# A change to a kernel

A Trainium2 kernel in raw Bass. Each change is traced through the code before it is run; then its result is given, and at the end why.

## The inputs

From the reference program:

~~~python
kernel_name = 'mk_prb_d4_jaxref_r8_775e81'
~~~

The reference program's inputs, by name, type and shape:

~~~text
L0_attn_inputs: float32 [16, 256, 128]
L0_attn_W_in: float32 [128, 512]
L0_attn_K_conv: float32 [4, 1, 256]
L0_attn_b_conv: float32 [256]
L0_attn_W_x: float32 [128, 96]
L0_attn_W_dt: float32 [64, 256]
L0_attn_b_dt: float32 [256]
L0_attn_A_log: float32 [256, 16]
L0_attn_D: float32 [256]
L0_attn_W_out: float32 [256, 128]
L0_attn_b_out: float32 [128]
L0_ffn_norm_weight: float32 [128]
L0_ffn_router_weight: float32 [16, 128]
L0_ffn_router_bias: float32 [16]
L0_ffn_fc1_weight: float32 [12, 512, 128]
L0_ffn_fc1_bias: float32 [12, 512]
L0_ffn_fc2_weight: float32 [12, 128, 512]
L0_ffn_fc2_bias: float32 [12, 128]
L0_ffn_constant_vectors: float32 [2, 128]
L1_attn_Wq: float32 [128, 128]
L1_attn_bq: float32 [128]
L1_attn_Wk: float32 [128, 128]
L1_attn_bk: float32 [128]
L1_attn_Wv: float32 [128, 128]
L1_attn_bv: float32 [128]
L1_attn_Wo: float32 [128, 128]
L1_attn_bo: float32 [128]
L1_ffn_w1: float32 [8, 352, 128]
L1_ffn_w2: float32 [8, 128, 352]
L1_ffn_w3: float32 [8, 352, 128]
L1_ffn_new_w1: float32 [1, 352, 128]
L1_ffn_new_w2: float32 [1, 128, 352]
L1_ffn_new_w3: float32 [1, 352, 128]
L1_ffn_gate_weight: float32 [8, 128]
L1_ffn_new_gate_weight: float32 [1, 128]
L1_ffn_gate_bias: float32 [1]
L2_attn_w_qkv: float32 [128, 384]
L2_attn_b_qkv: float32 [384]
L2_attn_a_q: float32 [8, 16]
L2_attn_b_q: float32 [16, 8]
L2_attn_a_v: float32 [8, 16]
L2_attn_b_v: float32 [16, 8]
L2_attn_w_proj: float32 [128, 128]
L2_attn_b_proj: float32 [128]
L2_ffn_ln_g: float32 [128]
L2_ffn_ln_b: float32 [128]
L2_ffn_attn_w: float32 [128, 128]
L2_ffn_attn_b: float32 [128]
L2_ffn_gate_w: float32 [128, 8]
L2_ffn_w1: float32 [8, 128, 512]
L2_ffn_b1: float32 [8, 512]
L2_ffn_w2: float32 [8, 512, 128]
L2_ffn_b2: float32 [8, 128]
L2_ffn_next_w: float32 [128, 128]
L2_ffn_next_b: float32 [128]
L3_attn_ln_g: float32 [128]
L3_attn_ln_b: float32 [128]
L3_attn_W_in: float32 [128, 640]
L3_attn_b_in: float32 [640]
L3_attn_W_out: float32 [256, 128]
L3_attn_b_out: float32 [128]
L3_attn_gamma_q: float32 [128]
L3_attn_beta_q: float32 [128]
L3_attn_gamma_k: float32 [128]
L3_attn_beta_k: float32 [128]
L3_ffn_wg: float32 [128, 8]
L3_ffn_w1: float32 [8, 128, 512]
L3_ffn_b1: float32 [8, 512]
L3_ffn_w2: float32 [8, 512, 128]
L3_ffn_b2: float32 [8, 128]
~~~

## The kernel

This version passes the check below. Parts that the changes do not touch are left out, as marked.

~~~python
from collections import namedtuple
from contextlib import ExitStack, contextmanager
import concourse.bass as bass
from concourse import mybir
F32 = mybir.dt.float32
BF16 = mybir.dt.bfloat16
I32 = mybir.dt.int32
ALU = mybir.AluOpType
ACT = mybir.ActivationFunctionType
AX_X = mybir.AxisListType.X
P = 128
D = 128
BATCH, T = 16, 256
N = BATCH * T
NT = N // P
QT = T // P
# ... lines 17 to 20 left out
ROW, ID, WEIGHT, BLANKS = D + 2, D, D + 1, 4
TAKEN = -1e30
EXP_CENTRE = 2e-6
DI, DS, DTR, TAPS = 256, 16, 64, 4
DC = DI // P
E0, CAP0, F0, FIRST_MLP0 = 16, 512, 512, 4
# ... lines 27 to 32 left out
FC = F0 // P
# ... lines 34 to 36 left out
    def __init__(self, eng, sem, base=0):
        self.eng, self.sem, self.base, self.n = eng, sem, base, 0
# ... lines 39 to 43 left out
    def step(self, ins):
        self.add(ins)
        self.wait()
@contextmanager
def section(nc, title, *names):
    sems = [nc.alloc_semaphore(f"{title}_{n}") for n in names]
    with ExitStack() as ctx:
        def sb(name, shape, dt=F32):
            return ctx.enter_context(nc.sbuf_tensor(f"{title}_{name}", shape, dt))
# ... lines 53 to 55 left out
def rows(ap):
    return ap.rearrange("p a b -> p (a b)")
def setup(nc, g, t, x_in):
    with section(nc, "setup", "filled", "consts") as s, nc.Block() as block:
# ... lines 60 to 66 left out
        def _(pool):
            for b, v in ((g.ident, 0.0), (g.ident_b, 0.0), (g.ones_b, 1.0), (g.before, 0.0),
                         (g.ones_row, 1.0), (g.zeros, 0.0)):
                nc.gpsimd.memset(b[:], v).then_inc(s.filled, 1)
            nc.gpsimd.memset(g.blank[:], 0.0).then_inc(s.filled, 1)
            pool.wait_ge(s.filled, 7)
            nc.gpsimd.iota(g.blank[:, :, ID].bitcast(I32), pattern=[[0, BLANKS]], base=2 * N, channel_multiplier=0,
                           allow_small_or_imprecise_dtypes=True).then_inc(s.consts, 1)
            for b in (g.ident, g.ident_b):
                nc.gpsimd.affine_select(out=b[:], in_=b[:], compare_op=ALU.not_equal, fill=1.0, base=0,
                                        pattern=[[-1, P]], channel_multiplier=1).then_inc(s.consts, 1)
            nc.gpsimd.affine_select(out=g.before[:], in_=g.before[:], compare_op=ALU.is_ge, fill=1.0, base=0,
                                    pattern=[[-1, P]], channel_multiplier=1).then_inc(s.consts, 1)
            pool.wait_ge(s.consts, 4)
def mark_rows(nc, g, marked, k, w):
    nc.gpsimd.iota(g.xn_row[:, :, ID].bitcast(I32), pattern=[[P, NT]], base=k * N, channel_multiplier=1,
                   allow_small_or_imprecise_dtypes=True).then_inc(marked, 1)
    nc.gpsimd.tensor_copy(g.xn_row[:, :, WEIGHT], w).then_inc(marked, 1)
# ... lines 85 to 300 left out
def mamba_front(nc, g, t, u, gate_d, delta, bc_d, r, disp, ybuf, scattered, f):
    SHIFTS = ((1, 0), (0, -1), (2, 1), (3, 2))
    AT_COUNT, AT_SIGMOID = 3, 3
    CH = 512
# ... lines 305 to 316 stand in the diff
        b_dt = s.sb("b_dt", [P, DC])
        dtx = s.sb("dtx", [P, 2, CH])
        bc = s.sb("bc", [W, 2, CH])
        with ExitStack() as early:
            job = routing(nc, g, s, lambda name, shape, dt=F32: early.enter_context(
                nc.sbuf_tensor(f"route0_{name}", shape, dt)), t, "route0", E0, 2, CAP0, FIRST_MLP0, r, banks=(4, 5),
                scale=r.r2[:])
# ... lines 324 to 335 left out
        with nc.Block() as block:
            @block.sync
            def _(sp):
                for dst, src in ((w_dt_in, "m_w_dt_in"), (w_bc, "m_w_bc"), (w_dt, "m_w_dt"), (b_dt, "m_b_dt")):
                    sp.dma_start(dst[:], t[src]).then_inc(s.delta_in, 16)
# ... lines 341 to 351 stand in the diff
                for b in range(BATCH):
                    sp.wait_ge(s.gate_ready, b + 1)
# ... lines 354 to 356 left out
                for ch in range(BESIDE, NCH):
                    store_rows(ch)
# ... lines 359 to 375 stand in the diff
                    x = g.xn_t[:, cols(ch)]
                    if ch == 0:
                        pe.wait_ge(s.delta_in, 64)
                    elif ch == BESIDE + 1:
                        pe.wait_ge(s.act_done, BATCH)
                    else:
                        pe.wait_ge(s.dtx_done, before(ch) + 1)
                        pe.wait_ge(s.bc_done, before(ch) + 1)
                    nc.tensor.matmul(g.ps[:, dt_bank(ch), :], w_dt_in[:], x, start=True, stop=True)
                    nc.tensor.matmul(g.ps[0:W, bc_bank(ch), :], w_bc[:], x, start=True,
                                     stop=True).then_inc(s.dt_ready, 1)
# ... lines 387 to 396 left out
                for b in range(BATCH):
                    p, at = b % 2, b * T
# ... lines 399 to 424 left out
            def _(act):
# ... lines 426 to 428 left out
                def exponent(ch):
                    act.wait_ge(s.abs_done, ch + 1)
                    nc.scalar.activation(e[:, :, cols(ch)], e[:, :, cols(ch)], ACT.Exp,
                                         scale=-1.0).then_inc(s.exp_done, 1)
# ... lines 433 to 468 left out
            def _(dve):
                def take(ch):
# ... lines 471 to 474 left out
                    nc.vector.tensor_copy(dtx[:, ch % 2], g.ps[:, dt_bank(ch), :]).then_inc(s.dtx_done, 1)
                    nc.vector.tensor_copy(bc[:, ch % 2], g.ps[0:W, bc_bank(ch), :]).then_inc(s.bc_done, 1)
                def give(ch):
                    dve.wait_ge(s.z_ready, ch + 1)
# ... lines 479 to 481 left out
                    ins.then_inc(s.zb_done, 1)
                def finish(ch):
                    dve.wait_ge(s.ln_done, ch + 1)
# ... lines 485 to 497 stand in the diff
                take(BESIDE)
                take(BESIDE + 1)
# ... lines 500 to 509 left out
                finish(NCH - 1)
def mamba_scan(nc, g, t, u, gate_d, delta, bc_d, disp, ybuf, r, scattered, f):
    TT = 2 * T
    NB = N // TT
    NQ = NB * DS
    NU = NQ * DC
# ... lines 516 to 522 stand in the diff
    TURN, UP0, UP1, DOWN0, DOWN1 = 0, 2, 4, 6, 7
# ... lines 524 to 536 stand in the diff
        du = s.sb("du", [P, 2, DC, TT])
        b_rows = s.sb("b_rows", [P, HELD, TT])
        c_rows = s.sb("c_rows", [P, HELD, TT])
        hc = s.sb("hc", [P, RING, TT])
# ... lines 541 to 556 stand in the diff
        def first(ap):
            return ap.rearrange("p (k t) -> p k t", t=T)[:, :, 0]
        def inner(ap):
            return ap.rearrange("p (k t) -> p k t", t=T)[:, :, 1:T]
# ... lines 561 to 573 stand in the diff
                def load_gate(b):
                    if b >= 1:
                        sp.wait_ge(s.yg_ready, b * DC)
                    sp.dma_start(gate[:], gate_d[:, :, span(b)]).then_inc(s.gate_in, 16)
                def load_b(q):
                    if q >= NQ:
                        return
                    b, n = divmod(q, DS)
                    if q >= HELD:
                        sp.wait_ge(s.bu_made, (q - HELD + 1) * DC)
                    sp.dma_start(b_rows[:, q % HELD], bc_d[:, n, span(b)].to_broadcast([P, TT])).then_inc(b_in[q % HELD], 16)
                def load_c(q):
                    if q >= NQ:
                        return
                    b, n = divmod(q, DS)
                    if q >= HELD:
                        sp.wait_ge(s.hc_ready, (q - HELD + 1) * DC)
                    sp.dma_start(c_rows[:, q % HELD], bc_d[:, DS + n, span(b)].to_broadcast([P, TT])
                                 ).then_inc(c_in[q % HELD], 16)
                def load_weights(e):
                    if e >= 2:
# ... lines 595 to 608 stand in the diff
                load_gate(0)
                load_weights(0)
                load_weights(1)
                for q in range(NQ):
                    b, n = divmod(q, DS)
                    load_b(q + HELD)
# ... lines 615 to 630 stand in the diff
            def _(pool):
                nc.gpsimd.memset(exp_centre[:], EXP_CENTRE).then_inc(s.zeroed, 1)
# ... lines 633 to 649 stand in the diff
                    b, n = divmod(q, DS)
                    if n == 0:
                        pool.wait_ge(s.du_ready, (b + 1) * DC)
                    pool.wait_ge(b_in[q % HELD], (q // HELD + 1) * 16)
                    for c in range(DC):
                        i = q * DC + c
                        if i >= AHEAD:
                            pool.wait_ge(s.scan_done, i - AHEAD + 1)
                        nc.gpsimd.tensor_tensor(bu[:, i % AHEAD], b_rows[:, q % HELD], du[:, b % 2, c],
                                                ALU.mult).then_inc(s.bu_made, 1)
# ... lines 660 to 669 stand in the diff
                    if b >= 1:
# ... lines 671 to 674 left out
                def sum_states(i):
                    q, c = divmod(i, DC)
                    pe.wait_ge(s.hc_ready, i + 1)
                    nc.tensor.matmul(g.ps[:, Y_BANK[c], :], g.ident[:], hc[:, i % RING], start=False,
                                     stop=(q % DS == DS - 1)).then_inc(s.sum_done, 1)
                def project(b, k):
                    if k == 0:
# ... lines 682 to 694 stand in the diff
                        if e is None:
                            continue
                        pe.wait_ge(s.act_done, (e + 1) * FC)
                        i = 2 * half + part
                        out = g.ps[:, E1_BANK, i * D:(i + 1) * D]
                        for f in range(FC):
# ... lines 701 to 703 left out
                        if i == CT - 1:
                            ins.then_inc(s.y_ready, 1)
                    for half, offset in ((0, UP0), (1, UP1)):
# ... lines 707 to 709 left out
                        if half == 0 and part == 0:
                            pe.wait_ge(ew_in[e % 2], (e // 2 + 1) * 16)
                            pe.wait_ge(s.xt_ready, e + 1)
                        if half == 0 and part == 1 and e >= 1:
                            pe.wait_ge(s.y_out, e)
                        if half == 1:
                            pe.wait_ge(s.act_done, e * FC + part + 1)
                        f = 2 * half + part
                        nc.tensor.matmul(g.ps[:, (E0_BANK, E1_BANK)[part], :], ew[:, e % 2, f * P:(f + 1) * P], ext[:],
# ... lines 719 to 729 stand in the diff
                    b, n = divmod(q, DS)
# ... lines 731 to 737 left out
                    sum_states(2 * q)
# ... lines 739 to 744 stand in the diff
            @block.scalar
            def _(act):
                act.wait_ge(s.zeroed, 1)
                def decay(i):
                    q, c = divmod(i, DC)
                    b, n = divmod(q, DS)
                    if i >= RING:
                        act.wait_ge(s.hc_ready, i - RING + 1)
                    nc.scalar.copy(first(g.ps[:, DA + i % RING, :]), g.zeros[:, 0:2])
                    nc.scalar.activation(inner(g.ps[:, DA + i % RING, :]), inner(delta[:, c, span(b)]), ACT.Exp,
                                         scale=a_neg[:, c, n:n + 1], bias=exp_centre[:]).then_inc(s.da_ready, 1)
# ... lines 756 to 758 left out
                def expert(q):
                    e = phase(q, A_TURN)
                    if e is not None:
                        act.wait_ge(s.turned, e + 1)
                        if e >= 1:
                            act.wait_ge(s.h_ready, e * FC)
                        nc.scalar.copy(ext[:], g.ps[:, E0_BANK, :]).then_inc(s.xt_ready, 1)
                    for half, offset in ((0, A_UP0), (1, A_UP1)):
                        e = phase(q, offset)
                        if e is None:
                            continue
                        for f, at in ((2 * half, E0_BANK), (2 * half + 1, E1_BANK)):
                            act.wait_ge(s.h_ready, e * FC + f + 1)
                            if e >= 1 and f == 0:
                                act.wait_ge(s.y_ready, e)
# ... lines 774 to 789 stand in the diff
                for q in range(NQ):
                    b, n = divmod(q, DS)
                    decay(2 * q)
# ... lines 793 to 811 stand in the diff
                v = nc.vector
                def unit(i):
                    q, c = divmod(i, DC)
                    dve.wait_ge(s.da_ready, i + 1)
                    dve.wait_ge(s.bu_made, i + 1)
                    states = g.ps[:, DA + i % RING, :]
# ... lines 818 to 820 left out
                    if c == 0:
                        dve.wait_ge(c_in[q % HELD], (q // HELD + 1) * 16)
                    if i >= RING:
                        dve.wait_ge(s.sum_done, i - RING + 1)
                    v.tensor_tensor(hc[:, i % RING], states, c_rows[:, q % HELD], ALU.mult).then_inc(s.hc_ready, 1)
                def gated(b, c):
                    dve.wait_ge(s.sum_done, ((b + 1) * DS - 1) * DC + c + 1)
                    if c == 0:
                        dve.wait_ge(s.gate_in, (b + 1) * 16)
                        if b >= 1:
                            dve.wait_ge(s.o_ready, b * PIECES)
                    v.tensor_tensor(yg[:, c], g.ps[:, Y_BANK[c], :], gate[:, c], ALU.mult).then_inc(s.yg_ready, 1)
# ... lines 833 to 849 stand in the diff
                    if b >= 1 and n == 0:
                        gated(b - 1, 0)
# ... lines 852 to 870 stand in the diff
def scatter(nc, pool, done, src, disp, r, top, tiles=range(NT)):
    for i in tiles:
        for k in range(top):
            pool.indirect_dma_start(disp, bass.IndirectOffsetOnAxis(ap=r.scat_i[:, k, i:i + 1], axis=0),
# ... lines 875 to 880 stand in the diff
    biased = title in ("route0", "route1")
    bias = r.bias if title == "route0" else sb("bias", [P, E])
    rev = sb("rev", [P, E])
    lg = sb("lg", [P, NT, E])
    p = sb("p", [P, NT, E])
    tmp = sb("tmp", [P, NT, E])
# ... lines 887 to 890 left out
    rm = sb("rm", [P, K, NT])
# ... lines 892 to 896 left out
    slot = sb("slot", [P, K, NT])
    keep = sb("keep", [P, K, NT])
    scat = sb("scat", [P, K, NT])
# ... lines 900 to 907 left out
    token = sb("token", [P, NT])
    far = sb("far", [P, K, NT])
# ... lines 910 to 918 left out
        ch = chosen[:].rearrange("p t e -> p (t e)")
# ... lines 920 to 982 left out
    def vector_place(dve):
# ... lines 984 to 1013 left out
        else:
# ... lines 1015 to 1019 left out
            if first:
                kept = far
                c.step(v.scalar_tensor_tensor(out=far[:], in0=rm[:], scalar=float(E - first), in1=keep[:],
                                              op0=ALU.is_le, op1=ALU.mult))
            c.step(v.scalar_tensor_tensor(out=scat[:], in0=kept[:], scalar=-OUT_OF_RANGE, in1=slot[:],
# ... lines 1025 to 1042 stand in the diff
                c.step(v.tensor_scalar(val[:], val[:], 0.5, 0.5, ALU.mult, ALU.add))
            c.step(v.tensor_tensor(val[:], val[:], keep[:], ALU.mult))
            if K == 1:
                c.step(v.tensor_copy(r.w[:], val[:]))
            else:
                c.step(v.tensor_tensor(sm[:], val[:, 0, :], val[:, 1, :], ALU.add))
                c.step(v.scalar_tensor_tensor(out=sm[:], in0=sm[:], scalar=0.0, in1=sm[:],
# ... lines 1050 to 1055 stand in the diff
                       allow_small_or_imprecise_dtypes=True).then_inc(s.r_iota, 1)
        nc.gpsimd.iota(jot[:], pattern=[[1, TILES1]], base=0, channel_multiplier=0,
                       allow_small_or_imprecise_dtypes=True).then_inc(s.r_iota, 1)
        nc.gpsimd.iota(token[:], pattern=[[P, NT]], base=0, channel_multiplier=1,
                       allow_small_or_imprecise_dtypes=True).then_inc(s.r_iota, 1)
# ... lines 1061 to 1079 left out
def grouped(nc, g, s, sb, disp, ybuf, r, w13, w2):
# ... lines 1081 to 1088 left out
    x_in, stored = (s.x_in0, s.x_in1), (s.stored0, s.stored1)
    def load_tokens(sp, j):
        sp.dma_start(xin[:, j % 2, :], disp[j * P:(j + 1) * P, :]).then_inc(x_in[j % 2], 16)
# ... lines 1092 to 1105 left out
        def transpose(j):
            if j >= NJ:
                return
            pe.wait_ge(x_in[j % 2], (j // 2 + 1) * 16)
            if j >= 4:
                pe.wait_ge(s.y_out, j - 3)
            nc.tensor.transpose(g.ps[:, 4 * (j % 2), 0:P], xin[:, j % 2, :], g.ident[:]).then_inc(s.turned, 1)
# ... lines 1113 to 1218 left out
        r.rows_i = c.enter_context(nc.sbuf_tensor("rows1", [P, 2, NT], I32))
        r.scat_i = c.enter_context(nc.sbuf_tensor("places1", [P, 2, NT], I32))
        r.w = c.enter_context(nc.sbuf_tensor("w1", [P, 2, NT], F32))
        r.tile_e = c.enter_context(nc.sbuf_tensor("tile_e", [1, TILES1], I32))
        disp = nc.dram_tensor("disp1", (TILES1 * P, D), F32, kind="Internal").ap()
        ybuf = nc.dram_tensor("ybuf1", (TILES1 * P, D), F32, kind="Internal").ap()
# ... lines 1225 to 1227 left out
        r.scattered, r.weights_in = m.scattered, m.weights_in
# ... lines 1229 to 1248 left out
def layer3(nc, g, t, out):
    with ExitStack() as c:
        r = Names()
        r.rows_i = c.enter_context(nc.sbuf_tensor("rows3", [P, 1, NT], I32))
        r.scat_i = c.enter_context(nc.sbuf_tensor("places3", [P, 1, NT], I32))
        r.w = c.enter_context(nc.sbuf_tensor("w3", [P, 1, NT], F32))
        disp = nc.dram_tensor("disp3", (E3 * CAP3, ROW), F32, kind="Internal").ap()
        ybuf = nc.dram_tensor("ybuf3", (N, D), F32, kind="Internal").ap()
        r.r2 = c.enter_context(nc.sbuf_tensor("factor3", [P, NT], F32))
        r.row = None
        gated_and_experts(nc, g, t, out, disp, ybuf, r)
def gated_and_experts(nc, g, t, out, disp, ybuf, r):
    EC = EG // P
    STEPS = 4 * BATCH
    CUTS = ((0, 3), (3, 2))
    NC = E3 * len(CUTS)
    CT, WIDE = CAP3 // P, 3 * P
    W2, B1, B2, WN = FC * P, 2 * FC * P, 2 * FC * P + FC, 2 * FC * P + FC + D
    FIRST = 31
    HELD = 3
    GRP = 4
    NGRP = NT // GRP
# ... lines 1271 to 1288 left out
        ex_in, ew_in, stored = (s.ex_in0, s.ex_in1, s.ex_in2), (s.ew_in0, s.ew_in1), (s.stored0, s.stored1)
# ... lines 1290 to 1302 left out
        xs = s.sb("xs", [P, 4, QT, D])
# ... lines 1304 to 1311 left out
        at = s.sb("at", [P, QT, T])
        gt = s.sb("gt", [P, EC, T])
        exin = s.sb("exin", [P, HELD, CT, ROW])
        ext = s.sb("ext", [P, 2, WIDE])
        eht = s.sb("eht", [P, 2, FC, WIDE])
        eyo = s.sb("eyo", [P, 2, CUTS[0][1], D])
        gb = s.sb("gb", [P, NT, D])
        gathered = s.sems[len(ROUTE):len(ROUTE) + NGRP]
# ... lines 1320 to 1325 left out
        def combined_at(step):
            return [j for j in range(NGRP) if combine_step(j) == step]
# ... lines 1328 to 1330 left out
                def load_weights(e):
                    sp.wait_ge(s.y_out, 2 * e - 2)
                    sp.dma_start(ew[:, e % 2], t["f3_packed"][e]).then_inc(ew_in[e % 2], 16)
                def load_tokens(e):
                    if e >= HELD:
                        for p in range(2):
                            sp.wait_ge(stored[p], landed(p, e - HELD + 1))
                    sp.dma_start(exin[:, e % HELD], disp[e * CAP3:(e + 1) * CAP3, :].rearrange("(t p) d -> p t d", p=P)
                                 ).then_inc(ex_in[e % HELD], 16)
# ... lines 1340 to 1650 left out
                def combine(j):
                    dve.wait_ge(s.f_taken, (j + 1) * GRP // QT)
                    dve.wait_ge(gathered[j], 16)
                    for i in range(j * GRP, (j + 1) * GRP):
                        vv.scalar_tensor_tensor(out=g.x[:, i, :], in0=gb[:, i, :], scalar=r.w[:, 0, i:i + 1],
                                                in1=g.x[:, i, :], op0=ALU.mult, op1=ALU.add).then_inc(s.combined, 1)
# ... lines 1657 to 1682 left out
def projections(nc, g, s, sb, w, b, q_parts, k_parts, early_load):
    CH = 512
    NCH = N // CH
# ... lines 1686 to 1689 left out
    stored = (s.p_stored0, s.p_stored1, s.p_stored2, s.p_stored3)
    def sync(sp):
        for ch in range(NCH):
# ... lines 1693 to 1703 left out
        for ch in range(NCH - PB, NCH):
# ... lines 1705 to 1707 left out
        for ch in range(NCH):
# ... lines 1709 to 1737 left out
        for ch in range(NCH):
# ... lines 1739 to 1763 left out
        for ch in range(NCH):
# ... lines 1765 to 1772 left out
def attention(nc, g, title, prologue, project, wv, bv, wo, bo, q_parts, k_parts, causal, scale, moe=None, disp=None,
# ... lines 1774 to 1778 left out
    RING = 4
    BUFS = 4
    KR, KM = 48, 50
    HR = P // 2
    W = 3 * P if causal else 2 * T
    LOADS = 12 * 16
    OT0, OT1, BACK, TURN, VALUES, OUT = 2, 3, 4, 5, 6, 7
# ... lines 1786 to 1789 left out
    GRP = 4
    NGRP = NT // GRP
    NCH = N // 512
# ... lines 1793 to 1817 left out
        gathered = s.sems[:NGRP]
# ... lines 1819 to 1875 left out
            gb = s.sb("gb", [P, NT, D])
# ... lines 1877 to 2265 left out
    job.products, job.tensor, job.first, job.last = product, tensor, first, last
# ... lines 2267 to 2275 left out
def dense_experts(nc, g, s, sb, t):
    MB, RUN = 2, N // 2 // E2
    C = MB * RUN
    CT = C // P
# ... lines 2280 to 2293 left out
    xs = sb("xs", [P, E2, CT, D])
# ... lines 2295 to 2304 left out
    def load_weights(sp, e):
        sp.dma_start(w[:, e % 2], t["f2_packed"][e]).then_inc(w_in[e % 2], 16)
# ... lines 2307 to 2462 left out
    job.root, job.variance, job.factor = root, variance, factor
    return job
# ... lines 2465 to 2479 stand in the diff
        r.row = t["f0_norm"].to_broadcast([P, D])
        r.bias = l.enter_context(nc.sbuf_tensor("router_bias0", [P, E0], F32))
# ... lines 2482 to 2484 left out
        f.a_neg = l.enter_context(nc.sbuf_tensor("a_neg", [P, DC, DS], F32))
# ... lines 2486 to 2506 left out
def program(nc, t, out):
    with ExitStack() as ctx:
        def sb(name, shape, dt=F32):
            return ctx.enter_context(nc.sbuf_tensor(name, shape, dt))
        g = Names()
        g.ps = ctx.enter_context(nc.psum_tensor("banks", [P, 8, 512], F32))
        g.x = sb("x_tok", [P, NT, D])
        g.xn_row = sb("xn_tok", [P, NT, ROW])
        g.xn = g.xn_row[:, :, 0:D]
        g.xn_t = sb("xn_t", [P, N])
        g.ident = sb("ident", [P, P])
        g.ident_b = sb("ident_b", [P, P], BF16)
        g.ones_b = sb("ones_b", [P, P], BF16)
        g.before = sb("before", [P, P], BF16)
        g.ones_row = sb("ones_row", [1, P])
        g.zeros = sb("zeros", [P, 512])
# ... lines 2523 to 2533 left out
def layouts(i):
    import numpy as np
    def c(a):
        return np.ascontiguousarray(a)
# ... lines 2538 to 2552 left out
    def pack(w1, b1, w2, b2):
        w1, b1, w2, b2 = (np.asarray(a) for a in (w1, b1, w2, b2))
        e, _, f = w1.shape
        return c(np.concatenate([
            w1, w2.reshape(e, f // P, P, D).transpose(0, 2, 1, 3).reshape(e, P, -1),
            b1.reshape(e, f // P, P).transpose(0, 2, 1), np.broadcast_to(b2[:, None, :], (e, P, D))], axis=2))
    o["f0_norm_col"] = cols(i["L0_ffn_norm_weight"])
# ... lines 2560 to 2566 stand in the diff
                        for k in ("w1", "w2", "w3", "gate_weight"))
    o["f1_gate"] = c(gate.T)
    o["f1_gate_b"] = c(np.concatenate([np.zeros(E1 - 1, np.float32), np.asarray(i["L1_ffn_gate_bias"])])[None, :])
    o["f1_w13"] = c(np.concatenate([w1.transpose(2, 0, 1), w3.transpose(2, 0, 1)], axis=2))
# ... lines 2571 to 2623 left out
~~~

## The check

Each version is built for the chip and then run in the instruction-level simulator with its race detector on. The run must end, and the outputs must be finite and agree with the reference within bounds. A version can fail by a data race, a semaphore race, a deadlock, NaN or inf, wrong values, a read of memory that it has not written, or a refusal by the build. The simulator fills memory that was never written with NaN and refuses most reads of bytes that still belong to an earlier tile.

## Change 1, to the kernel above

~~~diff
--- before.py
+++ after.py
@@ -305,12 +305,12 @@
     NCH = N // CH
     W = 2 * DS
     FROM, BESIDE = 6, 5
-    NEAR = (E0 - FIRST_MLP0) * CAP0
     with section(nc, "front", *ROUTE, "xz_ready", "gate_ready", "gate_out0", "gate_out1", "act_done", "biased",
-                 "b_out_in", "near_in", "delta_in", "dt_ready", "dtx_done", "z_ready", "zb_done", "bc_done",
+                 "marked", "const_added", "b_out_in", "rows_set", "delta_in", "dt_ready", "dtx_done", "z_ready", "zb_done", "bc_done",
                  "bc_out0", "bc_out1", "abs_done", "exp_done", "ln_done", "delta_done", "neg_a") as s:
         gate = s.sb("gate", [P, 2, DC, T])
         b_out = s.sb("b_out", [P, D])
+        consts = s.sb("consts", [P, 2, D])
         w_dt_in = s.sb("w_dt_in", [P, P])
         w_bc = s.sb("w_bc", [P, W])
         w_dt = s.sb("w_dt", [P, DI])
@@ -341,11 +341,10 @@
                 sp.dma_start(b_out[:], t["m_b_out"].to_broadcast([P, D])).then_inc(s.b_out_in, 16)
                 for dst, src in ((f.a_neg, "m_a_log"), (f.d_col, "m_d"), (f.w_out, "m_w_out")):
                     sp.dma_start(dst[:], t[src]).then_inc(f.scan_in, 16)
-                for i in range(2):
-                    sp.dma_start(ybuf[NEAR + i:NEAR + i + 1, :], t["f0_const"][1 - i:2 - i, :]).then_inc(s.near_in, 16)
-                sp.dma_start(ybuf[NEAR + 2:NEAR + 2 + N, :].rearrange("(t p) d -> p t d", p=P),
-                             g.xn[:]).then_inc(s.near_in, 16)
-                sp.dma_start(ybuf[NEAR + 2 + N:NEAR + 3 + N, :], g.zeros[0:1, 0:D]).then_inc(s.near_in, 16)
+                sp.dma_start(consts[:], t["f0_const"].to_broadcast([P, 2, D])).then_inc(s.b_out_in, 16)
+                for k in range(2):
+                    sp.dma_start(ybuf[k * N:(k + 1) * N, :].rearrange("(t p) d -> p t d", p=P),
+                                 g.xn[:]).then_inc(s.rows_set, 16)
                 def store_rows(ch):
                     sp.wait_ge(s.bc_done, ch + 1)
                     sp.dma_start(bc_d[0, :, cols(ch)], bc[:, ch % 2]).then_inc(bc_out[ch % 2], 16)
@@ -359,17 +358,21 @@
                 for p in range(2):
                     sp.wait_ge(gate_out[p], BATCH // 2 * 16)
                     sp.wait_ge(bc_out[p], NCH // 2 * 16)
-                sp.wait_ge(s.near_in, 64)
+                sp.wait_ge(s.rows_set, 32)
             @block.gpsimd
             def _(pool):
                 job.gpsimd(pool)
+                mark_choice(nc, g, s.marked, 0)
+                pool.wait_ge(s.marked, 1)
                 pool.wait_ge(s.r_placed, 1)
                 for i in range(SCATTERED_IN_FRONT):
-                    if i < SCATTERED_IN_FRONT - NCH + 1:
-                        pool.wait_ge(s.act_done, min(BATCH, 3 + 5 * i // 8))
-                    else:
-                        pool.wait_ge(s.ln_done, i - (SCATTERED_IN_FRONT - NCH))
-                    scatter(nc, pool, scattered, g.xn, disp, r, 2, range(i, i + 1))
+                    pool.wait_ge(s.act_done, min(BATCH, 3 + i // 2))
+                    for n in (2 * i, 2 * i + 1):
+                        if n == NT:
+                            pool.wait_ge(scattered, NT * 16)
+                            mark_choice(nc, g, s.marked, 1)
+                            pool.wait_ge(s.marked, 2)
+                        scatter_choice(nc, pool, scattered, disp, g, r, n)
             @block.tensor
             def _(pe):
                 def chunk(ch):
@@ -485,13 +488,22 @@
                     d = delta[:, :, cols(ch)]
                     nc.vector.scalar_tensor_tensor(out=d, in0=d, scalar=0.0, in1=e[:, :, cols(ch)],
                                                    op0=ALU.max, op1=ALU.add).then_inc(s.delta_done, 1)
+                def add_consts(j, tiles):
+                    for i in tiles:
+                        nc.vector.scalar_tensor_tensor(out=g.x[:, i, :], in0=consts[:, j, :], scalar=r.const_w[:, j, i:i + 1],
+                                                       in1=g.x[:, i, :], op0=ALU.mult,
+                                                       op1=ALU.add).then_inc(s.const_added, 1)
                 job.vector(dve)
-                dve.wait_ge(s.b_out_in, 16)
+                dve.wait_ge(s.b_out_in, 32)
                 nc.vector.tensor_tensor(g.x[:], g.x[:], b_out[:, None, :].to_broadcast([P, NT, D]),
                                         ALU.add).then_inc(s.biased, 1)
+                dve.wait_ge(s.biased, 1)
                 dve.wait_ge(s.delta_in, 64)
                 take(0)
                 for ch in range(1, BESIDE):
+                    if ch == 3:
+                        dve.wait_ge(s.const_added, NT)
+                    add_consts((ch - 1) // 2, range((ch - 1) % 2 * NT // 2, ((ch - 1) % 2 + 1) * NT // 2))
                     give(ch - 1)
                     take(ch)
                 give(BESIDE - 1)
@@ -516,7 +528,7 @@
     DA, E0_BANK, BO, E1_BANK = 0, 4, 5, 7
     Y_BANK = (3, 6)
     PIECES = TT // P
-    RING, HELD, AHEAD = 3, 4, 6
+    RING, HELD, AHEAD, HELD_X = 3, 4, 6, 4
     NE, CT = E0 - FIRST_MLP0, CAP0 // P
     W2, B1, B2, WN = FC * P, 2 * FC * P, 2 * FC * P + FC, 2 * FC * P + FC + D
     FIRST, SPACING = NT - SCATTERED_IN_FRONT + 3, 6
@@ -524,13 +536,15 @@
     A_TURN, A_UP0, A_UP1 = 2, 4, 6
     GRP, SLOTS = 4, 4
     NGRP = NT // GRP
-    Q_GATHER = FIRST + SPACING * (NE - 1) + 11
-    Q_LAST = NQ - 3
-    names = [f"gathered{j}" for j in range(NGRP)]
+    RESULT = DOWN1 + 5
+    Q_LOAD = FIRST + SPACING * (NE - 1) + RESULT + 4
+    Q_WEIGH, EACH = Q_LOAD + 2, 3
+    JOINED = NB - 2
+    names = [f"rows_in{j}" for j in range(NGRP)]
     with section(nc, "scan", *names, "skip_made", "zeroed", "du_ready", "bu_made",
                  "da_ready", "scan_done", "hc_ready", "sum_done", "yg_ready", "o_ready", "o_taken",
-                 "gate_in", "b_in0", "b_in1", "b_in2", "b_in3", "c_in0", "c_in1", "c_in2", "c_in3", "ew_in0", "ew_in1", "ex_in0", "ex_in1", "turned", "xt_ready", "h_ready",
-                 "act_done", "y_ready", "y_out", "stored", "weighted0", "weighted1", "combined") as s:
+                 "gate_in", "b_in0", "b_in1", "b_in2", "b_in3", "c_in0", "c_in1", "c_in2", "c_in3", "ew_in0", "ew_in1", "ex_in0", "ex_in1", "ex_in2", "ex_in3", "turned", "xt_ready", "h_ready",
+                 "act_done", "y_ready", "y_out", "stored", "weighted", "joined", "x_taken") as s:
         a_neg, d_col, w_out = f.a_neg, f.d_col, f.w_out
         d_diag = s.sb("d_diag", [P, DC, P])
         exp_centre = s.sb("exp_centre", [P, 1])
@@ -541,16 +555,16 @@
         yg = s.sb("yg", [P, DC, TT])
         gate = s.sb("gate", [P, DC, TT])
         ew = s.sb("ew", [P, 2, WN])
-        exin = s.sb("exin", [P, 2, CT, D])
+        exin = s.sb("exin", [P, HELD_X, CT, ROW])
         ext = s.sb("ext", [P, CAP0])
         eht = s.sb("eht", [P, FC, CAP0])
         eyo = s.sb("eyo", [P, CT, D])
         free = g.xn_t[:].rearrange("p (k t) -> p k t", t=TT)
         bu = free[:, 0:AHEAD]
         gb = g.xn[:].rearrange("p (j k i) d -> p j k i d", j=SLOTS, k=2)
-        gathered = s.sems[:NGRP]
-        weighted, weighted_bank = (s.weighted0, s.weighted1), (E0_BANK, E1_BANK)
-        ew_in, ex_in = (s.ew_in0, s.ew_in1), (s.ex_in0, s.ex_in1)
+        rows_in = s.sems[:NGRP]
+        join_bank = (E0_BANK, E1_BANK)
+        ew_in, ex_in = (s.ew_in0, s.ew_in1), (s.ex_in0, s.ex_in1, s.ex_in2, s.ex_in3)
         b_in, c_in = (s.b_in0, s.b_in1, s.b_in2, s.b_in3), (s.c_in0, s.c_in1, s.c_in2, s.c_in3)
         def span(b):
             return slice(b * TT, (b + 1) * TT)
@@ -561,13 +575,12 @@
         def phase(q, offset):
             e, rest = divmod(q - FIRST - offset, SPACING)
             return e if rest == 0 and 0 <= e < NE else None
-        def due(q):
-            if q < Q_GATHER:
-                return 0
-            return min(2 * NT, -(-(q - Q_GATHER + 1) * 2 * NT // (Q_LAST - 4 - Q_GATHER)))
-        def combined_at(q):
-            return range(due(q - 3) // (2 * GRP), due(q - 2) // (2 * GRP)) if 0 <= q < NQ else range(0)
-        last_groups = range(due(NQ - 3) // (2 * GRP), NGRP)
+        def weighted_at(q):
+            j, rest = divmod(q - Q_WEIGH, EACH)
+            return (j, rest) if 0 <= j < NGRP and rest < 2 else None
+        def joined_at(q):
+            j, rest = divmod(q - Q_WEIGH - 3, EACH)
+            return j if rest == 0 and 0 <= j < JOINED else None
         with nc.Block() as block:
             @block.sync
             def _(sp):
@@ -595,14 +608,17 @@
                         sp.wait_ge(s.y_ready, e - 1)
                     sp.dma_start(ew[:, e % 2], t["f0_packed"][e]).then_inc(ew_in[e % 2], 16)
                 def load_tokens(e):
-                    if e >= 2:
-                        sp.wait_ge(s.turned, e - 1)
-                    sp.dma_start(exin[:, e % 2], disp[e * CAP0:(e + 1) * CAP0, :].rearrange("(t p) d -> p t d", p=P)
-                                 ).then_inc(ex_in[e % 2], 16)
-                def store_result(e):
-                    sp.wait_ge(s.y_out, e + 1)
-                    sp.dma_start(ybuf[e * CAP0:(e + 1) * CAP0, :].rearrange("(t p) d -> p t d", p=P),
-                                 eyo[:]).then_inc(s.stored, 16)
+                    if e >= HELD_X:
+                        sp.wait_ge(s.stored, (e - HELD_X + 1) * CT * 16)
+                    sp.dma_start(exin[:, e % HELD_X], disp[e * CAP0:(e + 1) * CAP0, :].rearrange("(t p) d -> p t d", p=P)
+                                 ).then_inc(ex_in[e % HELD_X], 16)
+                def load_rows(j):
+                    if j >= SLOTS:
+                        sp.wait_ge(s.joined, j - SLOTS + 1)
+                    for k in range(2):
+                        at = k * N + j * GRP * P
+                        sp.dma_start(gb[:, j % SLOTS, k], ybuf[at:at + GRP * P, :].rearrange("(t p) d -> p t d", p=P)
+                                     ).then_inc(rows_in[j], 16)
                 for q in range(HELD):
                     load_b(q)
                     load_c(q)
@@ -615,16 +631,21 @@
                     load_c(q + HELD)
                     if q == FIRST - 2:
                         sp.wait_ge(scattered, 2 * NT * 16)
-                        load_tokens(0)
-                        load_tokens(1)
-                    e = phase(q, TURN + 1)
+                        for e in range(HELD_X):
+                            load_tokens(e)
+                    e = phase(q, DOWN1 + 2)
                     if e is not None and e + 2 < NE:
-                        load_tokens(e + 2)
-                    e = phase(q, DOWN1 + 2)
-                    if e is not None:
-                        store_result(e)
-                        if e + 2 < NE:
-                            load_weights(e + 2)
+                        load_weights(e + 2)
+                    e = phase(q, RESULT + 4)
+                    if e is not None and e + HELD_X < NE:
+                        load_tokens(e + HELD_X)
+                    if q == Q_LOAD:
+                        sp.wait_ge(s.stored, NE * CT * 16)
+                        for j in range(SLOTS):
+                            load_rows(j)
+                    j = joined_at(q - 1)
+                    if j is not None and j + SLOTS < NGRP:
+                        load_rows(j + SLOTS)
                     if b >= 1 and n == 2:
                         load_gate(b)
             @block.gpsimd
@@ -633,17 +654,12 @@
                 def inputs(b, c):
                     nc.gpsimd.tensor_tensor(du[:, b % 2, c], delta[:, c, span(b)], u[:, c, span(b)],
                                             ALU.mult).then_inc(s.du_ready, 1)
-                def fetch(n):
-                    i, k = divmod(n, 2)
-                    j = i // GRP
-                    if n == 0:
-                        pool.wait_ge(s.stored, NE * 16)
-                    if n % (2 * GRP) == 0 and j >= SLOTS:
-                        for choice in range(2):
-                            pool.wait_ge(weighted[choice], j - SLOTS + 1)
-                    pool.indirect_dma_start(gb[:, j % SLOTS, k, i % GRP, :], None, ybuf,
-                                            bass.IndirectOffsetOnAxis(ap=r.rows_i[:, k, i:i + 1], axis=0),
-                                            bounds_check=ybuf.shape[0] - 1, oob_is_err=False).then_inc(gathered[j], 16)
+                def give_back(e, i):
+                    if i == 0:
+                        pool.wait_ge(s.y_out, e + 1)
+                    place = exin[:, e % HELD_X, i, ID:ID + 1].bitcast(I32)
+                    pool.indirect_dma_start(ybuf, bass.IndirectOffsetOnAxis(ap=place, axis=0), eyo[:, i, :], None,
+                                            bounds_check=ybuf.shape[0] - 1, oob_is_err=False).then_inc(s.stored, 16)
                 for c in range(DC):
                     inputs(0, c)
                 for q in range(NQ):
@@ -660,10 +676,12 @@
                     if n in (5, 9) and b + 1 < NB:
                         inputs(b + 1, (n - 5) // 4)
                     if q < NT - SCATTERED_IN_FRONT:
-                        i = SCATTERED_IN_FRONT + q
-                        scatter(nc, pool, scattered, g.xn, disp, r, 2, range(i, i + 1))
-                    for n in range(due(q - 1), due(q)):
-                        fetch(n)
+                        for m in range(2):
+                            scatter_choice(nc, pool, scattered, disp, g, r, 2 * (SCATTERED_IN_FRONT + q) + m)
+                    for i in range(CT):
+                        e = phase(q, RESULT + i)
+                        if e is not None:
+                            give_back(e, i)
             @block.tensor
             def _(pe):
                 def skip_term(b, c):
@@ -682,13 +700,30 @@
                         pe.wait_ge(s.yg_ready, (b + 1) * DC)
                         if b >= 1:
                             pe.wait_ge(s.o_taken, b)
-                        if b == NB - 1:
-                            pe.wait_ge(s.combined, 2 * NGRP)
+                        if b >= JOINED:
+                            pe.wait_ge(s.weighted, 2 * (b + 1))
                     out = g.ps[:, BO, k * D:(k + 1) * D]
                     for c in range(DC):
                         nc.tensor.matmul(out, yg[:, c, k * P:(k + 1) * P], w_out[:, c, :], start=(c == 0), stop=False)
-                    nc.tensor.matmul(out, g.ident[:], g.x[:, b * PIECES + k, :], start=False,
-                                     stop=True).then_inc(s.o_ready, 1)
+                    ins = nc.tensor.matmul(out, g.ident[:], g.x[:, b * PIECES + k, :], start=False, stop=(b < JOINED))
+                    if b >= JOINED:
+                        for m in range(2):
+                            ins = nc.tensor.matmul(out, g.ident[:], gb[:, b % SLOTS, m, k, :], start=False, stop=(m == 1))
+                    ins.then_inc(s.o_ready, 1)
+                def join(j):
+                    pe.wait_ge(s.weighted, 2 * (j + 1))
+                    pe.wait_ge(s.o_taken, j + 1)
+                    if j == 0:
+                        pe.wait_ge(s.y_out, NE)
+                        pe.wait_ge(s.act_done, NE * FC)
+                    if j >= 2:
+                        pe.wait_ge(s.x_taken, j - 1)
+                    out = g.ps[:, join_bank[j % 2], :]
+                    nc.tensor.matmul(out, g.ident[:], rows(g.x[:, j * GRP:(j + 1) * GRP, :]), start=True, stop=False)
+                    for m in range(2):
+                        ins = nc.tensor.matmul(out.rearrange("p (i d) -> p i d", d=D), g.ident[:], gb[:, j % SLOTS, m],
+                                               start=False, stop=(m == 1))
+                    ins.then_inc(s.joined, 1)
                 def expert(q, part):
                     for half, offset in ((0, DOWN0), (1, DOWN1)):
                         e = phase(q, offset)
@@ -719,11 +754,11 @@
                                          start=True, stop=True).then_inc(s.h_ready, 1)
                     e = phase(q, TURN)
                     if e is not None and part == 1:
-                        pe.wait_ge(ex_in[e % 2], (e // 2 + 1) * 16)
+                        pe.wait_ge(ex_in[e % HELD_X], (e // HELD_X + 1) * 16)
                         if e >= 1:
                             pe.wait_ge(s.act_done, e * FC)
                         for i in range(CT):
-                            ins = nc.tensor.transpose(g.ps[:, E0_BANK, i * P:(i + 1) * P], exin[:, e % 2, i, :],
+                            ins = nc.tensor.transpose(g.ps[:, E0_BANK, i * P:(i + 1) * P], exin[:, e % HELD_X, i, 0:D],
                                                       g.ident[:])
                         ins.then_inc(s.turned, 1)
                 for q in range(NQ):
@@ -739,6 +774,9 @@
                     if b >= 1 and 2 <= n < 2 + PIECES:
                         project(b - 1, n - 2)
                     expert(q, 1)
+                    j = joined_at(q)
+                    if j is not None:
+                        join(j)
                 sum_states(NU - 1)
                 for k in range(PIECES):
                     project(NB - 1, k)
@@ -774,16 +812,15 @@
                             nc.scalar.activation(eht[:, f, :], g.ps[:, at, :], ACT.Gelu,
                                                  bias=ew[:, e % 2, B1 + f:B1 + f + 1]).then_inc(s.act_done, 1)
                 def weigh(j, k):
-                    act.wait_ge(gathered[j], 2 * GRP * 16)
-                    if j == 0:
-                        act.wait_ge(s.y_out, NE)
-                    else:
-                        act.wait_ge(s.combined, 2 * (j - 1) + k + 1)
+                    if k == 0:
+                        act.wait_ge(rows_in[j], 2 * 16)
                     for i in range(GRP):
-                        ins = nc.scalar.activation(g.ps[:, weighted_bank[k], i * D:(i + 1) * D],
-                                                   gb[:, j % SLOTS, k, i, :], ACT.Copy,
-                                                   scale=r.w[:, k, j * GRP + i:j * GRP + i + 1])
-                    ins.then_inc(weighted[k], 1)
+                        row = gb[:, j % SLOTS, k, i, :]
+                        ins = nc.scalar.activation(row, row, ACT.Copy, scale=r.w[:, k, j * GRP + i:j * GRP + i + 1])
+                    ins.then_inc(s.weighted, 1)
+                def take_joined(j):
+                    act.wait_ge(s.joined, j + 1)
+                    nc.scalar.copy(rows(g.x[:, j * GRP:(j + 1) * GRP, :]), g.ps[:, join_bank[j % 2], :]).then_inc(s.x_taken, 1)
                 def skip_scale(c):
                     nc.scalar.activation(d_diag[:, c, :], g.ident[:], ACT.Copy,
                                          scale=d_col[:, c:c + 1]).then_inc(s.skip_made, 1)
@@ -793,19 +830,15 @@
                     if q == 0:
                         for c in range(DC):
                             skip_scale(c)
-                    for j in combined_at(q - 1):
-                        weigh(j, 1)
                     decay(2 * q + 1)
                     if b >= 1 and n == 2 + PIECES:
                         take_out(b - 1)
                     expert(q)
-                    for j in combined_at(q):
-                        weigh(j, 0)
-                for j in combined_at(NQ - 1):
-                    weigh(j, 1)
-                for j in last_groups:
-                    for k in range(2):
-                        weigh(j, k)
+                    if weighted_at(q):
+                        weigh(*weighted_at(q))
+                    j = joined_at(q - 1)
+                    if j is not None:
+                        take_joined(j)
                 take_out(NB - 1)
             @block.vector
             def _(dve):
@@ -833,17 +866,9 @@
                 def take_result(e):
                     dve.wait_ge(s.y_ready, e + 1)
                     if e >= 1:
-                        dve.wait_ge(s.stored, e * 16)
+                        dve.wait_ge(s.stored, e * CT * 16)
                     v.tensor_tensor(eyo[:], g.ps[:, E1_BANK, :].rearrange("p (t d) -> p t d", d=D),
                                     ew[:, e % 2, None, B2:B2 + D].to_broadcast([P, CT, D]), ALU.add).then_inc(s.y_out, 1)
-                def combine(j, k):
-                    dve.wait_ge(weighted[k], j + 1)
-                    n = 2 * j + k
-                    if n:
-                        dve.wait_ge(s.combined, n)
-                    dve.wait_ge(s.o_taken, min((j + 1) * GRP // PIECES, NB - 1))
-                    xs = rows(g.x[:, j * GRP:(j + 1) * GRP, :])
-                    v.tensor_tensor(xs, g.ps[:, weighted_bank[k], :], xs, ALU.add).then_inc(s.combined, 1)
                 for q in range(NQ):
                     b, n = divmod(q, DS)
                     unit(2 * q)
@@ -852,19 +877,9 @@
                     e = phase(q, DOWN1 + 1)
                     if e is not None:
                         take_result(e)
-                    for j in combined_at(q - 1):
-                        combine(j, 0)
                     unit(2 * q + 1)
                     if b >= 1 and n == 0:
                         gated(b - 1, 1)
-                    for j in combined_at(q - 1):
-                        combine(j, 1)
-                for j in combined_at(NQ - 1):
-                    for k in range(2):
-                        combine(j, k)
-                for j in last_groups:
-                    for k in range(2):
-                        combine(j, k)
                 for c in range(DC):
                     gated(NB - 1, c)
 SCATTERED_IN_FRONT = 28
@@ -875,6 +890,13 @@
                                     src[:, i, :], None, bounds_check=disp.shape[0] - 1,
                                     oob_is_err=False).then_inc(done, 16)
 ROUTE = ("r_in", "r_iota", "r_step", "r_shift", "r_exp", "r_chosen", "r_pos", "r_placed", "r_done")
+def mark_choice(nc, g, marked, k):
+    nc.gpsimd.iota(g.xn_row[:, :, ID].bitcast(I32), pattern=[[P, NT]], base=k * N, channel_multiplier=1,
+                   allow_small_or_imprecise_dtypes=True).then_inc(marked, 1)
+def scatter_choice(nc, pool, done, disp, g, r, n):
+    k, i = divmod(n, NT)
+    pool.indirect_dma_start(disp, bass.IndirectOffsetOnAxis(ap=r.scat_i[:, k, i:i + 1], axis=0), g.xn_row[:, i, :], None,
+                            bounds_check=disp.shape[0] - 1, oob_is_err=False).then_inc(done, 16)
 def routing(nc, g, s, sb, t, title, n_exp, top, cap, first, r, banks=(1, 2), scale=None):
     E, K = n_exp, top
     LB, (POS, TOT) = 7, banks
@@ -1025,18 +1047,7 @@
                                           op0=ALU.mult, op1=ALU.add))
             c.step(v.tensor_scalar(r.scat_i[:], scat[:], OUT_OF_RANGE, None, ALU.add))
             dve.sem_inc(s.r_placed, 1)
-            if first:
-                c.step(v.tensor_tensor(slot[:], slot[:], far[:], ALU.mult))
-                c.step(v.tensor_scalar(scat[:], rm[:], float(E - 1), None, ALU.is_equal))
-                c.step(v.tensor_tensor(scat[:], scat[:], token[:, None, :].to_broadcast([P, K, NT]), ALU.mult))
-                c.step(v.scalar_tensor_tensor(out=scat[:], in0=rm[:], scalar=float((E - first) * cap - (E - first + 1)),
-                                              in1=scat[:], op0=ALU.add, op1=ALU.add))
-                c.step(v.tensor_scalar(far[:], rm[:], float(E), float(N - 1), ALU.is_equal, ALU.mult))
-                c.step(v.tensor_tensor(scat[:], scat[:], far[:], ALU.add))
-                c.step(v.scalar_tensor_tensor(out=scat[:], in0=rm[:], scalar=float(E - first + 1), in1=scat[:],
-                                              op0=ALU.is_ge, op1=ALU.mult))
-                c.step(v.tensor_tensor(r.rows_i[:], slot[:], scat[:], ALU.add))
-            else:
+            if not first:
                 c.step(v.tensor_tensor(r.rows_i[:], slot[:], keep[:], ALU.mult))
             if title == "route0":
                 dve.wait_ge(s.r_exp, 1)
@@ -1050,6 +1061,15 @@
                                               op0=ALU.is_le, op1=ALU.add))
                 c.step(v.reciprocal(sm[:], sm[:]))
                 c.step(v.tensor_tensor(r.w[:], val[:], sm[:, None, :].to_broadcast([P, K, NT]), ALU.mult))
+            if first:
+                for j in range(2):
+                    c.step(v.scalar_tensor_tensor(out=scat[:], in0=rm[:], scalar=float(E - 2 - j), in1=r.w[:],
+                                                  op0=ALU.is_equal, op1=ALU.mult))
+                    c.step(v.tensor_tensor(r.const_w[:, j, :], scat[:, 0, :], scat[:, 1, :], ALU.add))
+                c.step(v.tensor_scalar(far[:], rm[:], float(E - first), None, ALU.is_le))
+                c.step(v.scalar_tensor_tensor(out=far[:], in0=rm[:], scalar=float(E - 1), in1=far[:],
+                                              op0=ALU.is_equal, op1=ALU.add))
+                c.step(v.tensor_tensor(r.w[:], r.w[:], far[:], ALU.mult))
         dve.sem_inc(s.r_done, 1)
     def gpsimd(pool):
         nc.gpsimd.iota(rev[:], pattern=[[-1, E]], base=E, channel_multiplier=0,
@@ -2465,15 +2485,15 @@
 def layer0(nc, g, t, x_in):
     with ExitStack() as l:
         n = (E0 - FIRST_MLP0) * CAP0
-        disp = nc.dram_tensor("disp0", (n, D), F32, kind="Internal").ap()
-        ybuf = nc.dram_tensor("ybuf0", (n + 2 + N + 1, D), F32, kind="Internal").ap()
+        disp = nc.dram_tensor("disp0", (n, ROW), F32, kind="Internal").ap()
+        ybuf = nc.dram_tensor("ybuf0", (2 * N, D), F32, kind="Internal").ap()
         gate_d = nc.dram_tensor("gate0", (P, DC, N), F32, kind="Internal").ap()
         bc_d = nc.dram_tensor("states0", (1, 2 * DS, N), F32, kind="Internal").ap()
         m = l.enter_context(section(nc, "moe0", "scattered", "taps_in", "taps_scaled", "scan_in", "bias_in"))
         u = l.enter_context(nc.sbuf_tensor("u", [P, DC, N], F32))
         delta = l.enter_context(nc.sbuf_tensor("delta", [P, DC, N], F32))
         r = Names()
-        r.rows_i = l.enter_context(nc.sbuf_tensor("rows0", [P, 2, NT], I32))
+        r.const_w = l.enter_context(nc.sbuf_tensor("const_w0", [P, 2, NT], F32))
         r.scat_i = l.enter_context(nc.sbuf_tensor("places0", [P, 2, NT], I32))
         r.w = l.enter_context(nc.sbuf_tensor("w0", [P, 2, NT], F32))
         r.r2 = l.enter_context(nc.sbuf_tensor("factor0", [P, NT], F32))
@@ -2560,7 +2580,7 @@
     o["f0_norm"] = c(np.asarray(i["L0_ffn_norm_weight"])[None, :])
     o["f0_router"] = c(np.asarray(i["L0_ffn_router_weight"]).T)
     o["f0_router_b"] = c(np.asarray(i["L0_ffn_router_bias"])[None, :])
-    o["f0_const"] = c(np.asarray(i["L0_ffn_constant_vectors"]))
+    o["f0_const"] = c(np.asarray(i["L0_ffn_constant_vectors"])[None])
     o["f0_packed"] = pack(np.asarray(i["L0_ffn_fc1_weight"]).transpose(0, 2, 1), i["L0_ffn_fc1_bias"],
                           np.asarray(i["L0_ffn_fc2_weight"]).transpose(0, 2, 1), i["L0_ffn_fc2_bias"])
     w1, w2, w3, gate = (np.concatenate([np.asarray(i["L1_ffn_" + k]), np.asarray(i["L1_ffn_new_" + k])])
~~~

### Trace

1. Hunks in order.
- Front: drops `NEAR`/`near_in`; adds `marked`, `const_added`, `rows_set` and `consts` [P,2,D].
- SP: loads `consts` on `b_out_in` and fills both N-row halves of `ybuf` from `g.xn`.
- Pool: marks column `ID` of `g.xn_row` per choice and scatters `ROW`-wide rows.
- DVE: adds constants into `g.x`.
- Scan: `exin` gets 4 slots of `ROW`. `give_back` scatters `eyo` by place on `stored`, `load_rows` reads groups into `gb`, and ACT weighs in place. PE `join` uses banks 4 and 7, and ACT copies back.
- Routing: `rows_i` leaves layer 0; `const_w` and a masked `r.w` arrive.
- Shapes: `disp0` (n,ROW), `ybuf0` (2N,D), `f0_const` (1,2,D).

2. Constants. Does the weight go to the right vector? `rev` is iota base E step -1, so rm = E - e. The old row for rm=E-3 was NEAR+0, holding `f0_const[1]`; rm=E-2 was NEAR+1, holding `f0_const[0]`. The new `E - 2 - j` pairs j=0 with E-2 and j=1 with E-3, so the pairing is the same. The old zero expert was rm=E. The new `far` mask keeps rm<=12 and rm=15, so rm=16 gets weight 0, and 13 and 14 go only through `const_w`. `scat` and `far` are overwritten after `r.scat_i` is produced under `c.step`, so placement is unharmed.

3. `add_consts`. ch=1 gives j=0 tiles 0..15, ch=2 tiles 16..31, ch=3 j=1 tiles 0..15, ch=4 tiles 16..31. Each repeats a write of `g.x`. The first follows `dve.wait_ge(s.biased, 1)`; the second round follows `dve.wait_ge(s.const_added, NT)`, 32 increments. `b_out_in` gets 16 from each of two DMAs, and the wait is 32, the full sum, so it cannot pass early. The scalar is a [P,1] fp32 operand, legal for DVE.

4. Front scatter. Can the second marking overwrite IDs a DMA still reads? Trip i=0 issues n=0,1; i=15 issues 30,31. At i=16, n=32, `pool.wait_ge(scattered, NT * 16)` asks 512, exactly the 32 DMAs issued, so all have landed. `marked` 2 is waited before n=32. i=27 ends at n=55. Scan q=0..3 issues 56..63, for 1024 total, matching SP's wait at q=5. The SP copies of `g.xn` read columns 0..127; the mark writes column 128, different bytes.

5. Does a scatter read anything unwritten? `g.xn_row[:, i, :]` includes column `WEIGHT` = 129, which `mark_choice` does not write. The seven printed setup memsets do not include `xn_tok`; other initialisation is left out. The value goes to `exin` column 129, and no printed arithmetic uses it: the transpose takes `0:D` and the place takes `ID:ID+1`. Only copies would carry a NaN. This remains an open risk.

6. Unfilled `disp` slots. `g.blank` carries ID 2N, which `bounds_check=ybuf.shape[0] - 1` = 2N-1 drops. The lines that fill `disp0` are left out. The earlier kernel also loaded every slot, so some fill is implied, but whether it follows the new width is not visible. A zero ID would wrongly address row 0. This also remains open.

7. Does removing `store_result` expose `ew`? Its `sp.wait_ge(s.y_out, e + 1)` preceded `load_weights(e + 2)`, and DVE `take_result` reads `ew[:, e % 2, None, B2:B2 + D]`. The remaining explicit wait is only `y_ready` e+1. For e=0, SP loads at q=7+9=16; earlier in that trip `load_c(20)` waits `hc_ready` (20-4+1)*2=34. Units 32 and 33 are q=16, while `take_result(0)` stands in q=15 on DVE. The Trainium skill's PSUM page calls VectorE's queue strict FIFO, and `hc_ready` 34 comes from a later VectorE instruction than `take_result(0)`. The read has therefore finished by then. For e=9, q=70, the same relation holds. The order now comes through `load_c`.

8. Can `eyo` deadlock? Relative to expert e, `take_result(e)` is at 8 and `give_back` at 12..15. The next `take_result` is at 14 and waits `stored` (e+1)*64, needing Pool's i=3 at 15. Pool at 15 has its last unit 31, needing `scan_done` 26. DVE waits after unit 28, so 29 are done. Row b 15 was loaded at SP trip 11, whose waits are older. `load_tokens` at rel 10 waits the previous expert's `stored`, issued by Pool at 9. Pool's own `y_out` wait at 12 needs DVE at 8. No cycle follows.

9. `exin` slots. e=0..3 load at q=5. e=4 waits `stored` 64, after e=0's four scatters have read their places. e=11 has slot 3, and `ex_in` count 3 gives 48. Pool's read of the place follows the load through ex_in, turned, and y_out. Last give_back: 7+66+15=88; Q_LOAD=89; the wait is 768 = 12*4*16.

10. Groups. Q_WEIGH=91: `weigh(0,0)` q=91, `weigh(7,1)` q=113. `rows_in[j]` collects two DMAs, wait 32, the full count. `join(0)` is at q=94, `join(5)` at 109; SP loads group 4 at q=95 after `joined` 1, group 7 at 104 after `joined` 4. `weigh(4,0)` at 103 has its rows requested at 95. `ybuf` reads come after the `stored` wait, so scatters have landed.

11. Banks. `join(0)` waits `y_out` 12 and `act_done` 48, so banks 4 and 7 are no longer read by the experts. j=2 waits `x_taken` 1, freeing bank 4 again. `o_taken` j+1 covers the earlier `g.x` write: `take_out(5)` at 102, `join(5)` at 109. Each join streams 512 fp32 columns, one bank.

12. Last groups. Groups 6 and 7 are not joined; `project(6,0)` at q=114 waits `weighted` 14 (ACT q=110), and `project(7,0)` waits 16. Slots 2 and 3 match `b % SLOTS`. `o_ready` is on the final matmul in both branches.

13. Space. `exin` grows 4096 to 8320 bytes. Printed scan-time tiles total about 193 KB against roughly 208 KiB, with small unseen additions. `consts` adds 1 KiB in front, whose total cannot be formed.

14. Weighing: no printed access is left unordered and no wait lacks its increments. The riskiest new access is the reload of `ew` after `store_result` went, closed by `sp.wait_ge(s.hc_ready, (q - HELD + 1) * DC)`. The remaining doubts are the unwritten `WEIGHT` column and the unseen fill of `disp0`. The forecast is a pass, with those two as the likeliest ways to be wrong.

Verdict before the run: it passes the check (chance of passing: 68 in 100).

### Result

The version read memory that it had not written, or went out of bounds.

~~~text
RuntimeError: Attempt to read data for sbuf tensor xn_tok (id: 7) accessed memory that's partially uninitialized
~~~

## Trying a fix

Step 5 found it: `xn_tok` is `g.xn_row`, and `scatter_choice` sends `g.xn_row[:, i, :]`, whose column `WEIGHT` = 129 `mark_choice` leaves unwritten. A repair must write it for all `NT` tiles, counted before the first scatter; front's Pool block orders that on `marked`.

~~~diff
--- before.py
+++ after.py
@@ -363,6 +363,7 @@
             def _(pool):
                 job.gpsimd(pool)
+                nc.gpsimd.memset(g.xn_row[:, :, WEIGHT], 0.0).then_inc(s.marked, 1)
                 mark_choice(nc, g, s.marked, 0)
-                pool.wait_ge(s.marked, 1)
+                pool.wait_ge(s.marked, 2)
                 pool.wait_ge(s.r_placed, 1)
                 for i in range(SCATTERED_IN_FRONT):
@@ -372,5 +373,5 @@
                             pool.wait_ge(scattered, NT * 16)
                             mark_choice(nc, g, s.marked, 1)
-                            pool.wait_ge(s.marked, 2)
+                            pool.wait_ge(s.marked, 3)
                         scatter_choice(nc, pool, scattered, disp, g, r, n)
             @block.tensor
~~~

The memset writes column 129 of every row, and both increments are awaited before the first scatter; the second marking then brings `marked` to 3. The column lies outside `g.xn`, so the `ybuf` fills and the loads into `gb` do not touch it. No space is added. The unseen fill of `disp0`, step 6, was hidden by this failure and is the main doubt: blank slots need written rows and an ID of 2N. Chance of passing: 64 in 100.

The patched version passed the check.

The run confirms that a written column 129, counted on `marked` before the first scatter, removes the refusal; the patched version was not run on a chip. The patch gives the column a value and so removes the refused read. No printed line uses that value, so by the printed lines the program computes the same and the patch only quiets the check. `mark_choice` could write the column itself, as `mark_rows` does, with the waits on `marked` raised to match (not run). The sentence that a repair must write the column is too strict: rows that end at column `ID`, with `disp0`, its fill and `exin` narrowed to match, would not read it at all (not run). The forecast's "an ID of 2N" is too narrow: any ID above 2N-1 is dropped. The pass does not show how `disp0` is filled.

## Why change 1 failed

The check itself decides the case: it refuses a DMA's read of SBUF memory not written, even by a plain copy. The passing kernel was protected because its layer 0 scatter took `g.xn`, which is `g.xn_row[:, :, 0:D]`. On a chip, stray bytes would travel to `disp` and `exin` unused by the printed lines, so, as far as those show, only the checker objects (not run).

The trace in hindsight. Step 5 reached the right bytes, then asked whether printed arithmetic uses the value and left the matter as "an open risk", remarking that "Only copies would carry a NaN." That tested the wrong property: a DMA's source is a read whether or not its result is used.

Two printed comparisons pointed to the failure. `mark_rows` writes `ID` and then `WEIGHT`, while `mark_choice` has no second line; and the old call passed `g.xn` where the new one passes `g.xn_row[:, i, :]`.

Step 14 named the doubt but still forecast a pass, and called the reload of `ew` the riskiest access. The access that failed was the scatter's read of column `WEIGHT`, which that step listed only among the remaining doubts. The counts of steps 4, 9 and 10 hold on a recount. Step 6's doubt about the fill of `disp0` concerns lines that the repair does not change, and the patched version passed.

To carry over. When a change widens a DMA's source from a slice to the whole padded row, list a writer for every added column before the first transfer that reads it, or leave out of the transfer a column that nothing needs. Under this check a copied but unused column still counts as a read.
